# A change to a kernel

A Trainium2 kernel in raw Bass. Each change is traced through the code before it is run; then its result is given, and at the end why.

## The inputs

The reference program's inputs, by name, type and shape:

~~~text
x: float32 [4, 512, 256]
ctx_1024: float32 [4, 64, 256]
L0_attn_lambdas: float32 [6, 1, 1, 256]
L0_attn_k_A: float32 [256, 64]
L0_attn_k_B: float32 [64, 256]
L0_attn_g_A: float32 [256, 128]
L0_attn_g_B: float32 [128, 256]
L0_attn_w_A: float32 [256, 64]
L0_attn_w_B: float32 [64, 256]
L0_attn_w_miu: float32 [1, 1, 256]
L0_attn_a_A: float32 [256, 64]
L0_attn_a_B: float32 [64, 256]
L0_attn_a_time: float32 [1, 1, 256]
L0_attn_x_A: float32 [256, 192]
L0_attn_x_B: float32 [6, 32, 256]
L0_attn_x_miu: float32 [1, 1, 256]
L0_attn_x_time: float32 [4, 64]
L0_attn_gn_gamma: float32 [256]
L0_attn_gn_beta: float32 [256]
L0_attn_rW: float32 [256, 256]
L0_attn_kW: float32 [256, 256]
L0_attn_vW: float32 [256, 256]
L0_attn_oW: float32 [256, 256]
L0_xattn_Wq: float32 [16, 256, 16]
L0_xattn_bq: float32 [16, 16]
L0_xattn_Wk: float32 [16, 256, 16]
L0_xattn_bk: float32 [16, 16]
L0_xattn_Wv: float32 [16, 256, 16]
L0_xattn_bv: float32 [16, 16]
L0_xattn_Wo: float32 [256, 256]
L0_xattn_bo: float32 [256]
L0_ffn_Wg: float32 [256, 8]
L0_ffn_bg: float32 [8]
L0_ffn_W1: float32 [8, 256, 1024]
L0_ffn_W2: float32 [8, 256, 1024]
L0_ffn_W3: float32 [8, 1024, 256]
L1_attn_in_proj_w: float32 [4, 256, 1024]
L1_attn_conv_w: float32 [4, 512, 4]
L1_attn_conv_b: float32 [4, 512]
L1_attn_x_proj_w: float32 [4, 512, 48]
L1_attn_dt_proj_w: float32 [4, 16, 512]
L1_attn_dt_proj_b: float32 [4, 512]
L1_attn_A_log: float32 [4, 512, 16]
L1_attn_D: float32 [4, 512]
L1_attn_out_proj_w: float32 [4, 512, 256]
L1_attn_ln_w: float32 [4, 256]
L1_attn_ln_b: float32 [4, 256]
L1_xattn_fm_w: float32 [16, 16]
L1_xattn_fm_b: float32 [16]
L1_xattn_fc_w: float32 [256, 512]
L1_xattn_fc_b: float32 [256]
L1_ffn_ln1_g: float32 [256]
L1_ffn_ln1_b: float32 [256]
L1_ffn_w1: float32 [1024, 256]
L1_ffn_b1: float32 [1024]
L1_ffn_ln2_g: float32 [1024]
L1_ffn_ln2_b: float32 [1024]
L1_ffn_w2: float32 [256, 1024]
L1_ffn_b2: float32 [256]
~~~

## The kernel

This version passes the check below. Parts that the changes do not touch are left out, as marked.

~~~python
from contextlib import ExitStack
import numpy as np
import concourse.bass as bass
from concourse import mybir
F32 = mybir.dt.float32
BF16 = mybir.dt.bfloat16
U32 = mybir.dt.uint32
I32 = mybir.dt.int32
ALU = mybir.AluOpType
ACT = mybir.ActivationFunctionType
AX = mybir.AxisListType
ds, ts = bass.ds, bass.ts
P = 128
B, T, D = 4, 512, 256
TOK = B * T
NT = TOK // P
TPB = T // P
DC = D // P
LN_EPS = 1e-5
class Steps:
    def __init__(self, sem, names, before=0):
        self.sem, self.names, self.next, self.before = sem, names.split(), 0, before
# ... lines 23 to 27 left out
    def at(self, name, turn=0):
        return self.sem, (turn + self.before) * len(self.names) + self.names.index(name) + 2
# ... lines 30 to 34 left out
    def sb(name, shape, dt=F32):
        return ctx.enter_context(nc.sbuf_tensor(name, shape, dt))
# ... lines 37 to 41 left out
def hold(eng, m, at):
    eng.wait_ge(*at)
    eng.sem_inc(m.passed, 1)
# ... lines 45 to 52 left out
    sb, pb, sem = memory(nc, ctx)
    m = Shared()
    m.x = sb("x", [P, NT, D])
    m.ident = sb("ident", [P, P])
# ... lines 57 to 64 left out
    sb, pb, sem = memory(nc, ctx)
# ... lines 66 to 74 left out
    at = np.arange(width)
    out[:, at, :, at] = vectors.transpose(2, 0, 1)
    return out
def layout(inputs):
# ... lines 79 to 92 left out
    a["xattn_WoT"] = np.ascontiguousarray(a["L0_xattn_Wo"].T.reshape(16, 16, D).transpose(1, 0, 2).reshape(D, D))
    a["feature_map"] = np.ascontiguousarray(np.tile(a["L1_xattn_fm_w"].T, (8, 1)))
    a["feature_bias"] = np.ascontiguousarray(np.tile(a["L1_xattn_fm_b"], 8).reshape(P, 1))
    a["feature_bias_row"] = np.ascontiguousarray(np.tile(a["L1_xattn_fm_b"], 16))
    a["feature_out"] = np.ascontiguousarray(a["L1_xattn_fc_w"].T)
    for n in ("w1", "w2"):
        a[f"ffn_{n}_transposed"] = np.ascontiguousarray(a[f"L1_ffn_{n}"].T)
# ... lines 100 to 104 left out
def shape_constants():
    s, t = np.arange(P)[:, None] % 32, np.arange(32)[None, :]
    masks = []
    for w in (32, 16, 8):
        same = (s // w == t // w) & (s % w < w // 2) & (t % w >= w // 2)
        masks.append(np.stack([same, same], 1))
    same = s // 4 == t // 4
    masks.append(np.stack([same & (s < t), same & (s <= t)], 1))
    level = np.stack(masks, 1)
    level = np.repeat(level[:, :, None], 2, axis=2).reshape(P, 4, P)
    return {
        "carry_bound": np.tile(np.where((np.arange(NT) % TPB == TPB - 1)[:, None], 0.0, [[-3.4e38, 3.4e38]]).astype(np.float32), (P, 1, 1)),
        "up_to": np.triu(np.ones((P, P), np.float32)),
        "first_tile": np.tile((np.arange(NT) != 0).astype(np.float32), (P, 8, 1)),
# ... lines 119 to 125 stand in the diff
LN_VECTOR, LN_SCALAR = "lnstats lnmean lneps lnrstd lnout", "lnsqrt"
class ln_buffers:
    def __init__(self, sb, name, n):
        self.n = n
        self.stats, self.mv = sb(f"{name}_stats", [P, n, 6]), sb(f"{name}_mv", [P, n, 2])
        self.sd, self.rstd = sb(f"{name}_sd", [P, n]), sb(f"{name}_rstd", [P, n])
def ln_vector(nc, v, m, dve, act, turn, ln, src, dst, eps=LN_EPS, pre="ln"):
    ln_statistics(nc, v, m, dve, turn, ln, src, eps, pre)
    ln_normalise(nc, v, dve, act, turn, ln, src, dst, pre)
def ln_statistics(nc, v, m, dve, turn, ln, src, eps=LN_EPS, pre="ln"):
    hold(v, m, dve.done(turn))
    for i in range(ln.n):
        s = nc.vector.bn_stats(ln.stats[:, i, :], src(i))
    s.then_inc(*dve(pre + "stats"))
    hold(v, m, dve.at(pre + "stats", turn))
# ... lines 141 to 145 left out
def ln_normalise(nc, v, dve, act, turn, ln, src, dst, pre="ln"):
# ... lines 147 to 149 left out
    for i in range(ln.n):
        s = nc.vector.tensor_scalar(dst(i), src(i), ln.mv[:, i, 0:1], ln.rstd[:, i:i + 1], ALU.subtract, ALU.mult)
# ... lines 152 to 162 left out
H1, N1 = 4, 64
CH = 32
NCH = P // CH
# ... lines 166 to 168 left out
def rwkv_features(nc, g, m):
    with ExitStack() as ctx:
        sb, pb, sem = memory(nc, ctx)
# ... lines 172 to 196 left out
        bank = [pb(f"rf_p{i}", [P, 512]) for i in range(8)]
        mix_in, mixed_in, rw_in, kv_in, ag_in = (sem(f"rf_{n}_in") for n in ("mix", "mixed", "rw", "kv", "ag"))
        ready = sem("rf_ready")
        signal = lambda name, steps: Steps(sem(f"rf_{name}"), steps, 2)
# ... lines 201 to 219 left out
        with nc.Block() as block:
            @block.sync
            def _(sp):
# ... lines 223 to 225 left out
                def chunks(n):
                    return g[n].rearrange("(c p) n -> p c n", p=P)
                xB = g["L0_attn_x_B"].rearrange("a k n -> (a k) n")
                rows(0)
                sp.dma_start(m.ident[:, :], g["identity"]).then_inc(m.consts_in, 16)
                sp.dma_start(vec[:, :], g["rwkv_columns"]).then_inc(mix_in, 16)
                sp.dma_start(xA[:, :, :], chunks("L0_attn_x_A")).then_inc(mix_in, 16)
                sp.dma_start(xB0[:, :], xB[0:P, :]).then_inc(mixed_in, 16)
                sp.dma_start(xB1[:, :], xB[P:192, :]).then_inc(mixed_in, 16)
                sp.dma_start(wT["rW"][:, :, :], chunks("rW_transposed")).then_inc(rw_in, 16)
                sp.dma_start(lowA["w"][:, :, :], chunks("L0_attn_w_A")).then_inc(rw_in, 16)
                sp.dma_start(lowB["w"][:, :], g["L0_attn_w_B"]).then_inc(rw_in, 16)
                sp.dma_start(lowA["k"][:, :, :], chunks("L0_attn_k_A")).then_inc(kv_in, 16)
                sp.dma_start(wT["kW"][:, :, :], chunks("kW_transposed")).then_inc(kv_in, 16)
                sp.dma_start(lowB["k"][:, :], g["L0_attn_k_B"]).then_inc(kv_in, 16)
                sp.dma_start(wT["vW"][:, :, :], chunks("vW_transposed")).then_inc(kv_in, 16)
                rows(1)
                for n in "ag":
                    sp.dma_start(lowA[n][:, :, :], chunks(f"L0_attn_{n}_A")).then_inc(ag_in, 16)
# ... lines 245 to 250 left out
            def _(v):
# ... lines 252 to 313 left out
                def bonus(b):
                    v.wait_ge(*pe_t.at("bonus", b))
                    tsc(m.bonus[:, TPB * b:TPB * b + TPB, :], bank[3][:, 0:TPB * H1].rearrange("p (t h) -> p t h", t=TPB), -1.0, None, ALU.mult).then_inc(*dve_t("bonus"))
# ... lines 317 to 339 left out
            def _(a):
# ... lines 341 to 365 left out
                for b in range(B):
# ... lines 367 to 387 left out
                    for h in range(2):
                        a.wait_ge(*pe.at(f"pv{h}", b))
                        nc.scalar.activation(m.v[:, TPB * b + 2 * h:TPB * b + 2 * h + 2, :], bank[h][:, :].rearrange("p (t n) -> p t n", t=2), ACT.Copy).then_inc(*act(f"v{h}"))
                    a.wait_ge(*pe.at("pa1", b))
                    nc.scalar.activation(low[0:64, :], bank[2][0:64, :], ACT.Copy).then_inc(*act("la"))
# ... lines 393 to 403 left out
                    for h in range(2):
                        a.wait_ge(*pe.at(f"pg{2 + h}", b))
                        nc.scalar.activation(m.g[:, TPB * b + 2 * h:TPB * b + 2 * h + 2, :], bank[h][:, :].rearrange("p (t n) -> p t n", t=2), ACT.Copy).then_inc(*act(f"g{h}"))
# ... lines 407 to 524 left out
def rwkv_scan(nc, g, m):
    LEVELS = [(32, 15), (16, 7), (8, 3), (4, 1)]
    NL = len(LEVELS)
    W2 = DC * P
    HP = range(DC)
    with ExitStack() as ctx:
        sb, pb, sem = memory(nc, ctx)
        dif = sb("rs_dif", [P, NL + 3, W2])
        Ep, Em = sb("rs_Ep", [P, NL + 2, W2]), sb("rs_Em", [P, NL + 1, W2])
        left = sb("rs_left", [P, NL, 2, W2])
        right = sb("rs_right", [P, NL, 2, W2])
        base = sb("rs_base", [P, 3, W2])
        rt = sb("rs_rt", [P, 2, DC, P])
        Eend = sb("rs_Eend", [P, 2, DC * NCH])
# ... lines 539 to 558 stand in the diff
        each = lambda name: " ".join(f"{name}{h}" for h in heads) + " "
        pe = signal("tensor", "tr " + each("lv") + each("q") + " ".join(f"n{h}{k}" for k in range(5) for h in heads) + " rp mn y1")
# ... lines 561 to 567 stand in the diff
        def flat(arr, it):
            return arr[:, ds(it, 1), :, :].rearrange("p o c n -> p (o c n)")
        def later(ap, l):
            width = LEVELS[l][0]
            ap = ap.rearrange("p k (g w) -> p k g w", w=width)
            return ap[:, :, :, width // 2:] if l < LAST else ap
        def level_out(h, l):
            width, n = LEVELS[l][0], 2 * CH if l < LAST else 4 * CH
            return bank[h][:, l * 2 * CH:l * 2 * CH + n].rearrange("p (k g w) -> p k g w", k=4, g=CH // width)
        def rt_of(it):
            return rt[:, ds(it % 2, 1), :, :].rearrange("p o c n -> p (o c) n")
# ... lines 579 to 604 stand in the diff
                def factors(j):
                    a.wait_ge(*dvf.at("dif", j))
                    nc.scalar.activation(Ep[:, :, :], dif[:, 0:NL + 2, :], ACT.Exp).then_inc(*acf("ep"))
                    nc.scalar.activation(Em[:, :, :], dif[:, 2:NL + 3, :], ACT.Exp, scale=-1.0).then_inc(*acf("em"))
                def state_y(it):
                    a.wait_ge(*pes.at("y", it))
                    y = m.y[:, ds(it, 1), :, :].rearrange("p o c (x i) -> p (o c) x i", x=2)
                    for odd, bk in ((0, bank[7]), (1, bank[4])):
                        i = nc.scalar.activation(y[:, :, odd, :], bk[:, 0:P].rearrange("p (c i) -> p c i", c=DC), ACT.Copy)
                    i.then_inc(*acs("y"))
                def body(it, state=True, following=True):
                    a.wait_ge(*pe.at("tr", it))
                    a.wait_ge(*pool.at(f"xa{H1 - 1}", it - 1))
                    nc.scalar.activation(tm[:, 0:2, :], bank[2][:, :].rearrange("p (x n) -> p x n", x=2), ACT.Copy)
                    nc.scalar.activation(tm[:, 2, :], bank[3][:, 0:W2], ACT.Copy).then_inc(*act("tm"))
                    if state:
# ... lines 621 to 632 stand in the diff
                    for q in range(NCH):
                        i = nc.scalar.activation(NN[:, q, :, :], bank[q][:, 0:W2].rearrange("p (h x i) -> p h x i", h=DC, x=2)[:, :, 1, :], ACT.Copy)
                    i.then_inc(*act("nn"))
                factors(0)
                body(0, state=False)
                with a.Fori(1, NT - 1) as it:
                    body(it)
                body(NT - 1, following=False)
                state_y(NT - 1)
            @block.vector
# ... lines 643 to 649 stand in the diff
                for h in heads:
                    nc.vector.memset(full(Ac[h]), 0.0)
                def decay(j):
                    c = dif[:, 1, :]
                    v.wait_ge(*acf.at("em", j - 1))
                    v.wait_ge(*dvf.turns(j))
                    nc.vector.tensor_tensor_scan(c, reset[:, :], flat(m.w, j), 0.0, ALU.mult, ALU.add).then_inc(*dvf("cum"))
                    v.wait_ge(*dvf.at("cum", j))
                    nc.vector.tensor_tensor(dif[:, 0, :], c, flat(m.w, j), ALU.subtract)
                    for row, (width, ref) in enumerate(LEVELS + [(CH, CH - 1)]):
                        cg = c.rearrange("p (n w) -> p n w", w=width)
                        i = nc.vector.tensor_tensor(dif[:, 2 + row, :].rearrange("p (n w) -> p n w", w=width), cg,
                                                    cg[:, :, ref:ref + 1].broadcast_to([P, W2 // width, width]), ALU.subtract)
                    i.then_inc(*dvf("dif"))
                def wide(arr, j, n=W2):
                    return arr[:, ds(j, 1), :, :].rearrange("p o c n -> p o (c n)")[:, :, W2 - n:].broadcast_to([P, NL, n])
                def left_factors(j):
                    v.wait_ge(*acf.at("em", j))
                    v.wait_ge(*pe.at(f"lv{H1 - 1}", j - 1))
                    stt(left[:, :, 0, 1:], Ep[:, 2:, 0:W2 - 1], MAX_FACTOR, wide(m.a, j, W2 - 1), ALU.min, ALU.mult)
# ... lines 670 to 673 left out
                def base_factors(j):
                    nc.vector.tensor_tensor(base[:, AT, :], Ep[:, 0, :], flat(m.a, j), ALU.mult)
                    nc.vector.tensor_tensor(base[:, BT, :], Em[:, NL, :], flat(m.b, j), ALU.mult)
                    nc.vector.tensor_tensor(base[:, KT, :], Em[:, NL, :], flat(m.kk, j), ALU.mult)
                    v.wait_ge(*dve.at("rp", j - 2))
                    nc.vector.tensor_tensor(rt_of(j).rearrange("p c n -> p (c n)"), Ep[:, 1, :], flat(m.r, j), ALU.mult).then_inc(*dvf("base"))
                    v.wait_ge(*dve.at("mt", j - 2))
                    nc.vector.tensor_copy(Eend[:, ds(j % 2, 1), :].rearrange("p o n -> p (o n)"),
                                          Ep[:, 1, :].rearrange("p (n w) -> p n w", w=CH)[:, :, CH - 1]).then_inc(*dvf("end"))
                def state_step(it, q):
# ... lines 684 to 686 left out
                    for po in (0, N1):
                        i = nc.vector.tensor_tensor(S[po:po + N1, q + 1, :, :], bank[5 + po // N1][po:po + N1, 0:P].rearrange("p (c i) -> p c i", c=DC),
                                                    NN[po:po + N1, q, :, :], ALU.add)
                    i.then_inc(*dvs(f"s{q}"))
                def carry(it):
                    v.wait_ge(*pes.at("y", it))
                    v.wait_ge(*dvs.at(f"s{NCH - 1}", it))
                    at = lambda k: bound[:, ds(it, 1), k:k + 1].rearrange("p o n -> p (o n)")
                    nc.vector.tensor_scalar(S[:, 0, :, :], S[:, NCH, :, :], at(0), at(1), ALU.max, ALU.min).then_inc(*dvs("carry"))
                def body(it, state=True, following=True):
                    for h in heads:
                        if state:
                            state_step(it - 1, h)
# ... lines 700 to 706 stand in the diff
                                                      later(levelmask[:, l, :].rearrange("p (k t) -> p k t", k=4), l), level_out(h, l)).then_inc(*dve(f"ac{h}{l}"))
                    if state:
                        carry(it - 1)
# ... lines 710 to 722 stand in the diff
                        base_factors(it + 1)
                    v.wait_ge(*pe.at("mn", it))
                    for q in range(NCH):
                        for hp in HP:
                            n = hp * NCH + q
                            i = stt(MT[:, q, hp, :], eye64[:, :], Eend[:, ds(it % 2, 1), n:n + 1].rearrange("p o n -> p (o n)"),
                                    bank[q][:, hp * P:hp * P + N1], ALU.mult, ALU.add)
# ... lines 730 to 735 left out
                with v.Fori(1, NT - 1) as it:
                    body(it)
                body(NT - 1, following=False)
                for q in range(NCH):
                    state_step(NT - 1, q)
                carry(NT - 1)
            @block.tensor
# ... lines 743 to 750 stand in the diff
                def state_step(it, q):
                    hold(t, m, dvs.at(f"s{q - 1}", it) if q else dvs.at("carry", it - 1))
                    for h in heads:
                        hp, po = half[h]
                        i = mm(bank[5 + h % 2][po:po + N1, hp * N1:(hp + 1) * N1], MT[po:po + N1, q, hp, :], S[po:po + N1, q, hp, :], start=True, stop=True)
                    i.then_inc(*pes(f"s{q}"))
                def state_y(it):
                    for h in heads:
                        hp, po = half[h]
                        for q in range(NCH):
                            s = slice(CH * q, CH * q + CH)
                            i = mm(y_out(h)[s, :], RT[po:po + N1, hp, s], S[po:po + N1, q, hp, :], start=False, stop=h >= 2)
                    i.then_inc(*pes("y"))
                def levels(h):
                    hp, po = half[h]
                    for l in range(NL):
                        for bk in range(2):
                            for q in range(NCH):
                                at = hp * P + CH * q
                                i = mm(level_out(h, l)[CH * q:CH * q + CH, 2 * bk:2 * bk + 2], right[po:po + N1, l, bk, at:at + CH],
                                       later(left[po:po + N1, l, :, at:at + CH], l), start=True, stop=True)
                    i.then_inc(*pe(f"lv{h}"))
                def body(it, state=True):
                    hold(t, m, dvf.at("end", it))
                    hold(t, m, dve.at("mt", it - 1))
                    hold(t, m, act.at("nn", it - 1))
                    for x in range(3):
                        for hp in HP:
                            i = nc.tensor.transpose(bank[2 + x // 2][:, (x % 2) * W2 + hp * P:(x % 2) * W2 + hp * P + P], base[:, x, hp * P:(hp + 1) * P], m.ident[:, :])
                    i.then_inc(*pe("tr"))
                    for h in heads:
                        if state:
                            state_step(it - 1, h)
                        if h == 2:
                            hold(t, m, act.at("tm", it))
                        levels(h)
                    if state:
                        state_y(it - 1)
                    t.wait_ge(*pool.at("vs", it))
# ... lines 790 to 814 stand in the diff
                        for h in heads:
                            hp, po = half[h]
                            hc = slice(h * N1, (h + 1) * N1)
                            o = bank[q][po:po + N1, hp * P:(hp + 1) * P]
                            mm(o[:, 0:N1], W[h][s, :], tm[s, BT, hc], start=True, stop=True)
                            mm(o[:, N1:], tm[s, BT, hc], U[h][s, :], start=True, stop=False)
                            i = mm(o[:, N1:], tm[s, KT, hc], vs[s, hc], start=False, stop=True)
                    i.then_inc(*pe("mn"))
                    t.wait_ge(*dve.at("rp", it))
# ... lines 824 to 831 stand in the diff
                    body(it)
                hold(t, m, dve.at("mt", NT - 1))
                for q in range(NCH):
                    state_step(NT - 1, q)
                state_y(NT - 1)
def rwkv_output(nc, g, m):
    with ExitStack() as ctx:
        sb, pb, sem = memory(nc, ctx)
        oWT = sb("ro_oWT", [P, DC, D])
        gamma, beta = sb("ro_gamma", [P, D]), sb("ro_beta", [P, D])
        NG = TPB * H1
# ... lines 843 to 846 left out
        bank = [pb(f"ro_p{i}", [P, 512]) for i in range(4)]
        weights_in = sem("ro_weights_in")
        signal = lambda name, steps: Steps(sem(f"ro_{name}"), steps, 1)
# ... lines 850 to 852 left out
        with nc.Block() as block:
# ... lines 854 to 859 left out
            def _(po):
                begin(po, pool)
                po.wait_ge(weights_in, 48)
                with po.Fori(0, B) as b:
# ... lines 864 to 870 left out
                    nc.gpsimd.tensor_tensor(full(vb), full(vb), beta[:, :].rearrange("p (o n) -> p o n", o=1).broadcast_to([P, TPB, D]), ALU.add).then_inc(*pool("beta"))
            @block.vector
            def _(v):
# ... lines 874 to 876 left out
                def gated(b):
# ... lines 878 to 883 left out
                    tt(full(z), full(z), gamma[:, :].rearrange("p (o n) -> p o n", o=1).broadcast_to([P, TPB, D]), ALU.mult).then_inc(*dve_z("gamma"))
# ... lines 885 to 934 left out
def cross_attention(nc, g, m):
# ... lines 936 to 939 left out
    with ExitStack() as ctx:
        sb, pb, sem = memory(nc, ctx)
        W = {n: sb(f"ca_W{n}", [P, DC, D]) for n in "qkv"}
# ... lines 943 to 960 left out
        bank = [pb(f"ca_p{i}", [P, 512]) for i in range(8)]
        context_in, weights_in = sem("ca_context_in"), sem("ca_weights_in")
        us = range(UN)
        signal = lambda name, steps: Steps(sem(f"ca_{name}"), steps, 1)
# ... lines 965 to 970 left out
        with nc.Block() as block:
            @block.sync
            def _(sp):
# ... lines 974 to 979 left out
                for dst, src in loads:
                    sp.dma_start(dst, src).then_inc(weights_in, 16)
            n_loads = 16 * 8
            @block.gpsimd
            def _(po):
# ... lines 985 to 990 left out
                def body(b, following=True):
                    for u in us:
# ... lines 993 to 995 left out
                        nc.gpsimd.tensor_tensor(A[:, u % NE, :, :], E[:, u % NE, :, :],
                                                sm[:, u % NE, :].rearrange("p (h o) -> p h o", o=1).broadcast_to([P, HC, SK]), ALU.mult).then_inc(*pool_u(f"nm{u}"))
# ... lines 998 to 1004 left out
            def _(a):
                begin(a, act_h, act_u, act_t)
                def copy_x(b):
# ... lines 1008 to 1011 left out
                    nc.scalar.activation(cT[:, :, :], bank[2][:, 0:D].rearrange("p (c n) -> p c n", c=DC), ACT.Copy).then_inc(*act_h("xT"))
# ... lines 1013 to 1020 left out
                def body(b, tail=True, following=True):
                    def at(u):
                        a.wait_ge(*pe_u.at(f"at{u}", b))
                        tl, c = u // DC, u % DC
                        nc.scalar.activation(aT[:, c, :, tl * P:(tl + 1) * P], bank[6 + u % 2][:, :].rearrange("p (j n) -> p j n", j=NPAIR), ACT.Copy).then_inc(*act_u(f"at{u}"))
# ... lines 1026 to 1051 left out
            def _(v):
# ... lines 1053 to 1055 left out
                def head(b):
# ... lines 1057 to 1066 left out
                    tt(full(Vbd), vv[:, :].rearrange("p (j x k) -> p j x k", j=H2 // 2, x=2),
                       m.headsum[:, :].rearrange("p (o x k) -> p o x k", o=1, k=1).broadcast_to([P, H2 // 2, 2, K2]), ALU.mult).then_inc(*dve_h("vbd"))
                def finish(b):
# ... lines 1070 to 1076 left out
                    tt(xv, xv, bo[:, :].rearrange("p (o n) -> p o n", o=1).broadcast_to([P, TPB, D]), ALU.add).then_inc(*dve_t("bo"))
                    x = lambda i: m.x[:, ds(TPB * b + i, 1), :].rearrange("p o n -> p (o n)")
                    ln_vector(nc, v, m, dve_t, act_t, b, ln, x, x)
                def body(b, tail=True):
                    def wide(t, u):
                        return t[:, u % NE, :].rearrange("p (h o) -> p h o", o=1).broadcast_to([P, HC, SK])
                    def sums(u):
                        v.wait_ge(*act_u.at(f"ex{u}", b))
                        nc.vector.tensor_reduce(sm[:, u % NE, :], E[:, u % NE, :, :], AX.X, ALU.add).then_inc(*dve_u(f"sm{u}"))
                        v.wait_ge(*dve_u.at(f"sm{u}", b))
                        nc.vector.reciprocal(sm[:, u % NE, :], sm[:, u % NE, :]).then_inc(*dve_u(f"rc{u}"))
                    for u in us:
                        v.wait_ge(*pe_u.at(f"sc{u}", b))
                        s = bank[4 + u % 2][:, :].rearrange("p (h s) -> p h s", h=HC)
                        nc.vector.tensor_reduce(mx[:, u % NE, :], s, AX.X, ALU.max).then_inc(*dve_u(f"mx{u}"))
# ... lines 1092 to 1107 left out
            def _(t):
# ... lines 1109 to 1118 left out
                def projections(b):
# ... lines 1120 to 1124 left out
                    product(nc, bank[3][:, 0:D], [(cT[:, c, :], W["v"][:, c, :]) for c in range(DC)]).then_inc(*pe_h("qkv"))
                def body(b, following=True):
                    def at(u):
                        t.wait_ge(*pool_u.at(f"nm{u}", b))
                        if u == 0:
                            t.wait_ge(*dve_t.at("res", b - 1))
                        if u >= 2:
                            t.wait_ge(*act_u.at(f"at{u - 2}", b))
                        for j in range(NPAIR):
                            i = nc.tensor.transpose(bank[6 + u % 2][:, j * P:(j + 1) * P], A[:, u % NE, 2 * j:2 * j + 2, :].rearrange("p h s -> p (h s)"), m.ident[:, :])
                        i.then_inc(*pe_u(f"at{u}"))
# ... lines 1136 to 1175 left out
    sb, pb, sem = memory(nc, ctx)
# ... lines 1177 to 1183 left out
def expert_weights(sp, g, m, e, buf):
    for dst, name in ((m.W12[buf][0], "L0_ffn_W1"), (m.W12[buf][1], "L0_ffn_W2"), (m.W3[buf], "L0_ffn_W3")):
        sp.dma_start(full(dst), g[name][ds(e, 1), :, :].rearrange("o (c p) n -> p (o c) n", p=P)).then_inc(m.w_in[buf], 16)
def moe_route(nc, g, m):
    with ExitStack() as ctx:
        sb, pb, sem = memory(nc, ctx)
# ... lines 1190 to 1200 left out
        before, seq = sb("mr_before", [P, E8, NT]), sb("mr_seq", [P, NT, E8])
# ... lines 1202 to 1204 left out
        bank = [pb(f"mr_p{i}", [P, 512]) for i in range(4)]
# ... lines 1206 to 1214 left out
        with nc.Block() as block:
            @block.sync
            def _(sp):
                for dst, src in ((full(Wg), g["L0_ffn_Wg"].rearrange("(c p) n -> p c n", p=P)), (full(bg), g["L0_ffn_bg"].partition_broadcast(P)),
                                 (full(upto), g["up_to"]), (full(first), g["first_tile"]), (full(expert), g["expert_number"])):
                    sp.dma_start(dst, src).then_inc(weights_in, 16)
                sp.wait_ge(m.zeroed, 1)
                sp.dma_start(m.rows_in.rearrange("(t p) n -> p t n", p=P),
                             m.zero[:, :].rearrange("p (o n) -> p o n", o=1).broadcast_to([P, SLOTS // P, D])).then_inc(m.rows_zero, 16)
# ... lines 1224 to 1262 left out
            def _(v):
# ... lines 1264 to 1267 left out
                with v.Fori(0, B) as b:
                    turn_free(v, m, b, act)
                    v.wait_ge(*pe.at("lg", b))
                    tt(logits[:, ds(TPB * b, TPB), :], bank[2][:, 0:TPB * E8].rearrange("p (t e) -> p t e", t=TPB),
                       bg[:, :].rearrange("p (o e) -> p o e", o=1).broadcast_to([P, TPB, E8]), ALU.add).then_inc(*dve("lg"))
# ... lines 1273 to 1305 left out
                nc.vector.tensor_reduce(full(pos), full(pick), AX.X, ALU.add).then_inc(*dve2("pos"))
# ... lines 1307 to 1325 left out
def moe_experts(nc, g, m):
# ... lines 1327 to 1329 left out
    with ExitStack() as ctx:
        sb, pb, sem = memory(nc, ctx)
# ... lines 1332 to 1338 left out
        bank = [pb(f"me_p{i}", [P, 512]) for i in range(8)]
# ... lines 1340 to 1352 left out
        with nc.Block() as block:
# ... lines 1354 to 1379 left out
            def _(a):
# ... lines 1381 to 1389 left out
                for n in ns:
# ... lines 1391 to 1404 left out
                    nc.scalar.activation(buf[0:CT[2][1], 2, :], bank[7][0:CT[2][1], 0:D], ACT.Copy).then_inc(*act("o"))
# ... lines 1406 to 1464 left out
        sb, pb, sem = memory(nc, ctx)
# ... lines 1466 to 1474 left out
SU, CU = DSTATE // SPLIT, 2
NBUF, NBC = 4, 3
def mamba(nc, g, m):
# ... lines 1478 to 1481 left out
    with ExitStack() as ctx:
        sb, pb, sem = memory(nc, ctx)
        scratch = nc.dram_tensor("mamba_BC", [TURNS, 2 * DSTATE, T], F32, kind="Internal").ap()
# ... lines 1485 to 1508 left out
        bank = [pb(f"mb_p{i}", [P, 512]) for i in range(2)]
# ... lines 1510 to 1515 left out
        each = lambda *names: " ".join(f"{n}{c}" for c in ms for n in names)
        per = lambda *names: " ".join(f"{n}{k}{c}" for k in us for c in "ab" for n in names)
        signal = lambda name, steps, before=2: Steps(sem(f"mb_{name}"), steps, before)
# ... lines 1519 to 1537 left out
        def tiles(turn, i=0, n=TPB):
# ... lines 1539 to 1544 left out
        with nc.Block() as block:
            @block.sync
            def _(sp):
# ... lines 1548 to 1560 left out
                def load_bc(k, it):
                    e = k % HALF
                    src = scratch[it:it + 1, :, :].rearrange("o (x n) t -> (o x) n t", x=2)[:, SU * e:SU * (e + 1), :].partition_broadcast(P)
                    sp.dma_start(full(buffer(k, it)), src).then_inc(bc_in[(UN * it + k) % NBC], 16)
# ... lines 1565 to 1567 left out
                for dst, src in ((full(A), g["L1_attn_A_log"].rearrange("l (c p) n -> p (l c) n", p=P)),
                                 (full(colv), g["mamba_columns"])):
                    sp.dma_start(dst, src).then_inc(all_in, 16)
# ... lines 1571 to 1666 left out
            def _(a):
# ... lines 1668 to 1674 left out
                def copy_u(j, c):
# ... lines 1676 to 1678 left out
                    av(upad[:, c, DCONV - 1:], bank[c % 2][:, :], ACT.Copy).then_inc(*acf(f"u{c}"))
# ... lines 1680 to 1689 left out
                def copy_pr(j):
                    a.wait_ge(*ppf.at("pr", j))
                    a.wait_ge(bc_out, 16 * j)
                    av(pr[:, :], bank[0][0:DTR + 2 * DSTATE, :], ACT.Copy).then_inc(*acf("pr"))
# ... lines 1694 to 1715 left out
                def inputs(it, half):
                    kb, tb = before(half * HALF, it, 1)
                    a.wait_ge(*pof.at("du", it))
                    for c, part in enumerate("ab"):
                        a.wait_ge(*dvs.at(f"bx{kb}{part}", tb))
                        av(du[c][:, :], poly[:, half * CU + c, :], ACT.Copy).then_inc(*acd(f"du{half}{part}"))
# ... lines 1722 to 1899 left out
            def _(t):
                mm = nc.tensor.matmul
# ... lines 1902 to 1933 left out
                def rate(j, cs):
                    for c in cs:
                        t.wait_ge(*acf.at(f"d{c - 2}" if c >= 2 else "pr", j))
                        mm(bank[1 - c % 2][:, :], dt_w[:, c * P:(c + 1) * P], pr[0:DTR, :], start=True, stop=True).then_inc(*ppf(f"d{c}"))
# ... lines 1938 to 1993 left out
def feature_attention(nc, g, m):
# ... lines 1995 to 1999 left out
    with ExitStack() as ctx:
        sb, pb, sem = memory(nc, ctx)
# ... lines 2002 to 2019 left out
        bank = [pb(f"fa_p{i}", [P, 512]) for i in range(8)]
        context_in, weights_in, negated, mapped = sem("fa_context_in"), sem("fa_weights_in"), sem("fa_negated"), sem("fa_mapped")
        us = range(UN)
        signal = lambda name, steps: Steps(sem(f"fa_{name}"), steps, 2)
# ... lines 2024 to 2029 left out
        with nc.Block() as block:
            @block.sync
            def _(sp):
# ... lines 2033 to 2037 left out
                for dst, src in loads:
                    sp.dma_start(dst, src).then_inc(weights_in, 16)
# ... lines 2040 to 2042 left out
            def _(po):
                begin(po, pool_u)
                for b in range(B):
                    for u in us:
# ... lines 2047 to 2049 left out
                        nc.gpsimd.tensor_tensor(A[:, u % NE, :, :], E[:, u % NE, :, :],
                                                sm[:, u % NE, :].rearrange("p (h o) -> p h o", o=1).broadcast_to([P, HC, SK]), ALU.mult).then_inc(*pool_u(f"nm{u}"))
            @block.scalar
            def _(a):
                av = nc.scalar.activation
                begin(a, act_h, act_u, act_t, m.ws_a)
                def copy_x(j):
# ... lines 2057 to 2060 left out
                    av(cT[:, :, :], bank[2][:, 0:D].rearrange("p (c n) -> p c n", c=DC), ACT.Copy).then_inc(*act_h("xT"))
# ... lines 2062 to 2085 left out
                for b in range(B):
                    more = b + 1 < B
                    def at(u):
                        if u == 0:
                            a.wait_ge(*pe_t.at("o", b - 2))
                        a.wait_ge(*pe_u.at(f"at{u}", b))
                        tl, c = u // DC, u % DC
                        av(aT[:, b % 2, c, :, tl * P:(tl + 1) * P], bank[6 + u % 2][:, :].rearrange("p (j n) -> p j n", j=NPAIR), ACT.Copy).then_inc(*act_u(f"at{u}"))
# ... lines 2094 to 2114 left out
            def _(v):
# ... lines 2116 to 2119 left out
                tt(full(F), fm[:, :].rearrange("p (o e) -> p o e", o=1).broadcast_to([P, HC, K2]),
                   hmask[:, :].rearrange("p (h o) -> p h o", o=1).broadcast_to([P, HC, K2]), ALU.mult).then_inc(mapped, 1)
# ... lines 2122 to 2146 left out
                def finish(b):
                    v.wait_ge(*dve_t.at("res", b))
                    xv = m.x[:, TPB * b:TPB * b + TPB, :]
                    tt(xv, xv, fcb[:, :].rearrange("p (o n) -> p o n", o=1).broadcast_to([P, TPB, D]), ALU.add).then_inc(*dve_t("fcb"))
# ... lines 2151 to 2156 left out
                for b in range(B):
# ... lines 2158 to 2160 left out
                    def sums(u):
                        v.wait_ge(*act_u.at(f"ex{u}", b))
                        nc.vector.tensor_reduce(sm[:, u % NE, :], E[:, u % NE, :, :], AX.X, ALU.add).then_inc(*dve_u(f"sm{u}"))
                        v.wait_ge(*dve_u.at(f"sm{u}", b))
                        nc.vector.reciprocal(sm[:, u % NE, :], sm[:, u % NE, :]).then_inc(*dve_u(f"rc{u}"))
                    for u in us:
                        v.wait_ge(*pe_u.at(f"sc{u}", b))
                        s = bank[4 + u % 2][:, :].rearrange("p (h s) -> p h s", h=HC)
                        nc.vector.tensor_reduce(mx[:, u % NE, :], s, AX.X, ALU.max).then_inc(*dve_u(f"mx{u}"))
# ... lines 2170 to 2242 left out
                    def at(u):
                        t.wait_ge(*pool_u.at(f"nm{u}", b))
                        t.wait_ge(*(act_u.at(f"at{u - 2}", b) if u >= 2 else act_u.at(f"at{UN - 2 + u}", b - 1)))
                        for j in range(NPAIR):
                            i = nc.tensor.transpose(bank[6 + u % 2][:, j * P:(j + 1) * P], flat(A[:, u % NE, 2 * j:2 * j + 2, :]), m.ident[:, :])
                        i.then_inc(*pe_u(f"at{u}"))
# ... lines 2249 to 2276 left out
    sb, pb, sem = memory(nc, ctx)
# ... lines 2278 to 2284 left out
def weight_loads(sp, g, m):
    for dst, name in ((m.w1, "ffn_w1_transposed"), (m.w2, "ffn_w2_transposed")):
        sp.dma_start(full(dst), g[name].rearrange("(c p) n -> p c n", p=P)).then_inc(m.w_in, 16)
# ... lines 2288 to 2316 left out
def quantised_ffn(nc, g, m):
    with ExitStack() as ctx:
        sb, pb, sem = memory(nc, ctx)
# ... lines 2320 to 2331 left out
        bank = [pb(f"qf_p{i}", [P, 512]) for i in range(4)]
# ... lines 2333 to 2336 left out
        each = lambda *names: " ".join(f"{n}{q}" for q in tl for n in names)
        groups = lambda *names: " ".join(f"{n}{q}" for n in names for q in tl)
        signal = lambda name, steps: Steps(sem(f"qf_{name}"), steps, 2)
# ... lines 2340 to 2348 left out
        row = lambda n, w: rows[n][:, :].rearrange("p (o n) -> p o n", o=1).broadcast_to([P, TPB, w])
# ... lines 2350 to 2353 left out
        with nc.Block() as block:
            @block.sync
            def _(sp):
                def vectors(landed, names):
                    for n, src in names:
                        sp.dma_start(full(rows[n]), g[f"L1_ffn_{src}"].partition_broadcast(P)).then_inc(landed, 16)
# ... lines 2360 to 2366 left out
            def _(a):
# ... lines 2368 to 2372 left out
                def first_half(j):
# ... lines 2374 to 2378 left out
                    av(h1T[:, :, :].rearrange("p c t -> p (c t)"), tbank[0][:, :], ACT.Copy).then_inc(*act1("h1T"))
# ... lines 2380 to 2395 left out
                def copies(b):
                    for q in tl:
                        a.wait_ge(*pe2.at(f"h2T{q}", b))
                        a.wait_ge(*pe2.at(f"o{q}", b - 1))
                        av(h2T[:, q, :, :].rearrange("p c t -> p (c t)"), tbank[q % 2][:, :], ACT.Copy).then_inc(*acth(f"h2T{q}"))
# ... lines 2401 to 2423 left out
            def _(v):
# ... lines 2425 to 2437 left out
                def affine(dve, j, src, h, mean, inverse, gain, offset):
                    v.wait_ge(*dve.at("rstd", j))
                    for q in tl:
                        stt(h(q), src(q), mean[:, q, 0:1], gain, ALU.subtract, ALU.mult).then_inc(*dve(f"g{q}"))
# ... lines 2442 to 2444 left out
                def largest(dve, j, h, sc):
                    v.wait_ge(*dve.at(f"n{TPB - 1}", j))
                    nc.vector.tensor_reduce(sc["max"][:, :], h, AX.X, ALU.max, apply_absolute_value=True).then_inc(*dve("max"))
# ... lines 2448 to 2531 left out
                nc.vector.tensor_copy(identb[:, :], m.ident[:, :]).then_inc(ident_made, 1)
# ... lines 2533 to 2625 left out
~~~

## The check

Each version is built for the chip and then run in the instruction-level simulator with its race detector on. The run must end, and the outputs must be finite and agree with the reference within bounds. A version can fail by a data race, a semaphore race, a deadlock, NaN or inf, wrong values, a read of memory that it has not written, or a refusal by the build. The simulator fills memory that was never written with NaN and refuses most reads of bytes that still belong to an earlier tile.

## Change 1, to the kernel above

~~~diff
--- before.py
+++ after.py
@@ -119,7 +119,6 @@
         "expert_number": np.tile(np.arange(8, dtype=np.float32), (P, NT, 1)),
         "head_mask": (np.arange(P)[:, None] // 16 == np.arange(8)[None]).astype(np.float32),
         "level_masks": np.ascontiguousarray(level.astype(np.uint32)),
-        "block_mask": np.repeat((np.arange(P)[:, None] // 32 == np.arange(4)[None]).astype(np.float32)[:, :, None], 32, 2),
         "chunk_reset": np.tile((np.arange(256) % 32 != 0).astype(np.float32), (P, 1)),
         "eye_twice": np.tile(np.eye(64, dtype=np.float32), (2, 1)),
     }
@@ -539,20 +538,19 @@
         tm = sb("rs_tm", [P, 3, W2])
         vs = sb("rs_vs", [P, W2])
         Ac = [sb(f"rs_Ac{h}", [P, 2, 2, CH]) for h in range(H1)]
-        Abd = [sb(f"rs_Abd{h}", [P, 4, P]) for h in range(H1)]
-        PQX = [sb(f"rs_PQX{h}", [P, 3 * P]) for h in range(H1)]
+        PQ = [sb(f"rs_PQ{h}", [P, 2, CH]) for h in range(H1)]
+        X = [sb(f"rs_X{h}", [P, 2, N1]) for h in range(H1)]
         RT = sb("rs_RT", [P, DC, P])
         MT, NN = sb("rs_MT", [P, NCH, DC, N1]), sb("rs_NN", [P, NCH, DC, N1])
         S = sb("rs_S", [P, NCH + 1, DC, N1])
         levelmask = sb("rs_levelmask", [P, NL, 4 * CH], U32)
-        blockmask = sb("rs_blockmask", [P, NCH, CH])
         reset = sb("rs_reset", [P, W2])
         zeros = sb("rs_zeros", [P, P])
         bound = sb("rs_bound", [P, NT, 2])
         eye64 = sb("rs_eye64", [P, N1])
         bank = [pb(f"rs_p{i}", [P, 512]) for i in range(8)]
         AT, BT, KT = range(3)
-        BA, BR, KA, KR = range(4)
+        BA, BR, KA, KR = ((x, y) for x in range(2) for y in range(2))
         heads = range(H1)
         LAST = NL - 1
         signal = lambda name, steps: Steps(sem(f"rs_{name}"), steps, 1)
@@ -561,7 +559,7 @@
         dve = signal("vector", " ".join(f"ac{h}{l}" for h in heads for l in range(NL)) + " "
                      + " ".join(f"x{h}{k}" for k in range(5) for h in heads) + " rp mt")
         act = signal("scalar", "tm " + each("q") + " ".join(f"n{h}{k}" for k in range(4) for h in heads) + " nn")
-        pool = signal("pool", "vs " + each("xa") + each("bd"))
+        pool = signal("pool", "vs " + each("xa"))
         dvf, acf = signal("vector_f", "cum dif left right base end"), signal("scalar_f", "ep em")
         pes, dvs, acs = signal("tensor_s", "s0 s1 s2 s3 y"), signal("vector_s", "s0 s1 s2 s3 carry"), signal("scalar_s", "y")
         masks_in = sem("rs_masks_in")
@@ -579,26 +577,19 @@
         with nc.Block() as block:
             @block.sync
             def _(sp):
-                for dst, src in ((levelmask, g["level_masks"]), (blockmask, g["block_mask"]), (reset, g["chunk_reset"]),
+                for dst, src in ((levelmask, g["level_masks"]), (reset, g["chunk_reset"]),
                                  (eye64, g["eye_twice"]), (bound, g["carry_bound"])):
                     sp.dma_start(full(dst), src).then_inc(masks_in, 16)
             @block.gpsimd
             def _(po):
                 begin(po, pool)
-                po.wait_ge(masks_in, 80)
+                po.wait_ge(masks_in, 64)
                 with po.Fori(0, NT) as it:
                     hold(po, m, pe.at("y1", it - 1))
                     nc.gpsimd.tensor_copy(vs[:, :], m.v[:, ds(it, 1), :].rearrange("p o n -> p (o n)")).then_inc(*pool("vs"))
                     hold(po, m, act.at("tm", it))
                     for h in heads:
-                        nc.gpsimd.tensor_copy(PQX[h][:, 2 * P:2 * P + N1], tm[:, AT, h * N1:(h + 1) * N1]).then_inc(*pool(f"xa{h}"))
-                    for h in heads:
-                        po.wait_ge(*dve.at(f"ac{h}{LAST}", it))
-                        nc.gpsimd.tensor_tensor(
-                            Abd[h][:, :, :].rearrange("p m (q t) -> p m q t", q=NCH),
-                            Ac[h][:, :, :, :].rearrange("p x y (o t) -> p (x y) o t", o=1).broadcast_to([P, 4, NCH, CH]),
-                            blockmask[:, :, :].rearrange("p (o q) t -> p o q t", o=1).broadcast_to([P, 4, NCH, CH]),
-                            ALU.mult).then_inc(*pool(f"bd{h}"))
+                        nc.gpsimd.tensor_copy(X[h][:, 0, :], tm[:, AT, h * N1:(h + 1) * N1]).then_inc(*pool(f"xa{h}"))
             @block.scalar
             def _(a):
                 begin(a, act, acf, acs)
@@ -621,12 +612,13 @@
                         state_y(it - 1)
                     for h in heads:
                         a.wait_ge(*pe.at(f"q{h}", it))
-                        nc.scalar.activation(PQX[h][:, P:2 * P], bank[h][:, P:2 * P], ACT.Copy)
-                        nc.scalar.activation(PQX[h][:, 2 * P + N1:], bank[4 + h][:, N1:P], ACT.Copy).then_inc(*act(f"q{h}"))
+                        nc.scalar.activation(PQ[h][:, 1, :], bank[h][:, CH:2 * CH], ACT.Copy)
+                        nc.scalar.activation(X[h][:, 1, :], bank[4 + h][:, N1:P], ACT.Copy).then_inc(*act(f"q{h}"))
                     for k in range(4):
                         for h in heads:
+                            n = 2 if k < 3 else 1
                             a.wait_ge(*pe.at(f"n{h}{k}", it))
-                            nc.scalar.activation(PQX[h][:, 0:2 * P], bank[h][:, 0:2 * P], ACT.Copy).then_inc(*act(f"n{h}{k}"))
+                            nc.scalar.activation(PQ[h][:, 0:n, :], bank[h][:, 0:n * CH].rearrange("p (x t) -> p x t", x=n), ACT.Copy).then_inc(*act(f"n{h}{k}"))
                         if following and k == 1:
                             factors(it + 1)
                     a.wait_ge(*dve.at("mt", it))
@@ -643,7 +635,7 @@
             def _(v):
                 begin(v, dve, dvf, dvs)
                 stt = nc.vector.scalar_tensor_tensor
-                v.wait_ge(masks_in, 80)
+                v.wait_ge(masks_in, 64)
                 nc.vector.memset(left[:, :, 0, 0:1], 0.0)
                 nc.vector.memset(S[:, 0, :, :], 0.0)
                 nc.vector.memset(zeros[:, :], 0.0)
@@ -700,7 +692,6 @@
                         for l in range(NL):
                             if l == 0:
                                 hold(v, m, pe.at(f"lv{h}", it))
-                                hold(v, m, pool.at(f"bd{h}", it - 1))
                             else:
                                 hold(v, m, dve.at(f"ac{h}{l - 1}", it))
                             nc.vector.copy_predicated(later(Ac[h][:, :, :, :].rearrange("p x y t -> p (x y) t"), l),
@@ -710,13 +701,15 @@
                     for k in range(5):
                         for h in heads:
                             v.wait_ge(*pe.at(f"n{h}{k}", it))
-                            X = PQX[h][:, 2 * P:3 * P]
-                            nc.vector.tensor_tensor(X, bank[4 + h][:, 0:P], X, ALU.add).then_inc(*dve(f"x{h}{k}"))
+                            nc.vector.tensor_tensor(X[h][:, :, :], bank[4 + h][:, 0:P].rearrange("p (x i) -> p x i", x=2), X[h][:, :, :], ALU.add).then_inc(*dve(f"x{h}{k}"))
                         if following and k == 0:
                             decay(it + 1)
                     v.wait_ge(*pe.at("rp", it))
                     v.wait_ge(*pes.at("y", it - 1))
-                    nc.vector.tensor_tensor(RT[:, :, :], bank[4][:, 0:W2].rearrange("p (c n) -> p c n", c=DC), rt_of(it), ALU.add).then_inc(*dve("rp"))
+                    for q in range(NCH):
+                        s = slice(CH * q, CH * q + CH)
+                        i = nc.vector.tensor_tensor(RT[:, :, s], bank[4 + q][:, 0:DC * CH].rearrange("p (c n) -> p c n", c=DC), rt_of(it)[:, :, s], ALU.add)
+                    i.then_inc(*dve("rp"))
                     if following:
                         left_factors(it + 1)
                         right_factors(it + 1)
@@ -743,8 +736,11 @@
             def _(t):
                 mm = nc.tensor.matmul
                 begin(t, pe, pes)
-                W = [PQX[h][:, 2 * P:2 * P + N1] for h in heads]
-                U = [PQX[h][:, 2 * P + N1:3 * P] for h in heads]
+                W = [X[h][:, 0, :] for h in heads]
+                U = [X[h][:, 1, :] for h in heads]
+                quads = [slice(CH * q, CH * q + CH) for q in range(NCH)]
+                def chunks(h, kind):
+                    return Ac[h][:, kind[0], kind[1], :]
                 half = [(h // 2, N1 * (h % 2)) for h in heads]
                 def y_out(h):
                     return (bank[4] if h % 2 else bank[7])[:, half[h][0] * N1:(half[h][0] + 1) * N1]
@@ -790,25 +786,36 @@
                     hold(t, m, acs.at("y", it - 1))
                     hold(t, m, dvs.at(f"s{NCH - 1}", it - 1))
                     for h in heads:
-                        t.wait_ge(*pool.at(f"bd{h}", it))
-                        nc.tensor.transpose(bank[h][:, P:2 * P], Abd[h][:, BA, :], m.ident[:, :])
-                        mm(bank[4 + h][:, N1:P], Abd[h][:, KA, :], vs[:, h * N1:(h + 1) * N1], start=True, stop=True).then_inc(*pe(f"q{h}"))
+                        hold(t, m, dve.at(f"ac{h}{LAST}", it))
+                        for s in quads:
+                            mm(bank[h][s, CH:2 * CH], chunks(h, BA)[s, :], m.ident[s, s], start=True, stop=True)
+                        for s in quads:
+                            i = mm(bank[4 + h][s, N1:P], chunks(h, KA)[s, :], vs[s, h * N1:(h + 1) * N1], start=True, stop=True)
+                        i.then_inc(*pe(f"q{h}"))
                     for k in range(5):
                         for h in heads:
                             if k == 0:
-                                t.wait_ge(*act.at(f"q{h}", it))
+                                hold(t, m, act.at(f"q{h}", it))
+                                if h == 0:
+                                    hold(t, m, pool.at(f"xa{H1 - 1}", it))
                             else:
-                                t.wait_ge(*act.at(f"n{h}{k - 1}", it))
-                                t.wait_ge(*dve.at(f"x{h}{k - 1}", it))
-                            Pk = PQX[h][:, 0:P] if k else Abd[h][:, BA, :]
+                                hold(t, m, act.at(f"n{h}{k - 1}", it))
+                                hold(t, m, dve.at(f"x{h}{k - 1}", it))
+                            Pk, Qk = (PQ[h][:, 0, :] if k else chunks(h, BA)), PQ[h][:, 1, :]
+                            if k < 3:
+                                for s in quads:
+                                    mm(bank[h][s, CH:2 * CH], Pk[s, :], Qk[s, :], start=True, stop=True)
                             if k < 4:
-                                mm(bank[h][:, P:2 * P], Pk, PQX[h][:, P:2 * P], start=True, stop=True)
-                                mm(bank[h][:, 0:P], PQX[h][:, P:2 * P], Pk, start=True, stop=True)
-                            mm(bank[4 + h][:, 0:P], Pk, PQX[h][:, 2 * P:3 * P], start=True, stop=True).then_inc(*pe(f"n{h}{k}"))
+                                for s in quads:
+                                    mm(bank[h][s, 0:CH], Qk[s, :], Pk[s, :], start=True, stop=True)
+                            for s in quads:
+                                i = mm(bank[4 + h][s, 0:P], Pk[s, :], X[h][s, :, :].rearrange("p x i -> p (x i)"), start=True, stop=True)
+                            i.then_inc(*pe(f"n{h}{k}"))
                     t.wait_ge(*dve.at(f"x{H1 - 1}4", it))
                     for h in heads:
                         hp, po = half[h]
-                        i = mm(bank[4][po:po + N1, hp * P:(hp + 1) * P], W[h], Abd[h][:, BR, :], start=True, stop=True)
+                        for q, s in enumerate(quads):
+                            i = mm(bank[4 + q][po:po + N1, hp * CH:hp * CH + CH], W[h][s, :], chunks(h, BR)[s, :], start=True, stop=True)
                     i.then_inc(*pe("rp"))
                     for q in range(NCH):
                         s = slice(CH * q, CH * q + CH)
@@ -824,8 +831,10 @@
                     for yb in (bank[7], bank[4]):
                         mm(yb[:, 0:P], zeros[:, :], m.ident[:, :], start=True, stop=False)
                     for h in heads:
-                        mm(y_out(h), Abd[h][:, BR, :], U[h], start=False, stop=False)
-                        i = mm(y_out(h), Abd[h][:, KR, :], vs[:, h * N1:(h + 1) * N1], start=False, stop=False)
+                        for s in quads:
+                            mm(y_out(h)[s, :], chunks(h, BR)[s, :], U[h][s, :], start=False, stop=False)
+                        for s in quads:
+                            i = mm(y_out(h)[s, :], chunks(h, KR)[s, :], vs[s, h * N1:(h + 1) * N1], start=False, stop=False)
                     i.then_inc(*pe("y1"))
                 body(0, state=False)
                 with t.Fori(1, NT) as it:
~~~

### Trace

1. Hunks in order.
 - The constant `block_mask` goes.
 - `Abd` and `PQX` give way to `PQ[h]` [P,2,32] and `X[h]` [P,2,64]; `blockmask` goes; `BA..KR` become index pairs.
 - The pool signal drops `bd`, leaving 5 names.
 - Four mask loads remain, with waits of 64 on Pool and Vector.
 - Pool writes `X[h][:, 0, :]` only.
 - Scalar copies banks h and 4+h into `PQ` and `X`, with n = 1 at k = 3.
 - Vector loses the `bd` hold, adds into `X`, and builds `RT` from four banks 4..7.
 - Tensor works in 32×32 pieces: q, n, rp and y1.

2. Loads: levelmask, reset, eye64 and bound are 4 × 16 = 64, and both printed waits ask for 64. Shrunken buffers need no space sum. `dst, src` no longer names the removed constant.

3. Index pairs. The generator gives (0,0), (0,1), (1,0), (1,1) for BA, BR, KA, KR, the flattening `(x y)` that `Abd` used. The old matrix was block diagonal, block q being `Ac[32q:32q+32, x, y, :]`, and `chunks(h, kind)[s, :]` is that block. Off-block products were zero, so per-chunk products give the same numbers.

4. Who writes `Ac` before the Tensor engine reads it, now that `bd` is gone? Vector memsets it, then runs `copy_predicated`, the last level incrementing `ac{h}{LAST}`. Tensor does `hold(t, m, dve.at(f"ac{h}{LAST}", it))` before that head's first use. Ordered.

5. Can Vector overwrite `Ac` of turn it while Tensor still reads it for rp and y1? At turn it+1, level 0 does `hold(v, m, pe.at(f"lv{h}", it))` with its own turn number. On the Tensor queue lv of turn 1 follows y1 of turn 0, and `y1` is the last name of `pe`. The Trainium skill's TensorE page says that matmuls start and complete in program order, so lv{h} of turn 1 implies that y1 of turn 0 is over. The lost hold on `bd` protected a Pool read that no longer exists.

6. `X` writers. Pool writes half 0 after `act.at("tm", it)`; Scalar's `tm` waits for `pe` tr of that turn, which follows mn and y1 of the previous turn, the last readers. Vector's last write, x34, was awaited by Tensor before rp. Scalar writes half 1 after `pe` q{h}, which is later still. At k = 0 Tensor holds act q{h} for each head and, at h = 0, pool `xa3`; the counter reaches that value only after xa0 to xa2 too. So both halves exist before the moving read `X[h][s, :, :]`. Vector's in-place add waits for n{h}0, which lies behind both.

7. `PQ`: the q copy fills row 1. At k = 0, P is `Ac` and Q is row 1, so row 0 is not read unwritten. Scalar's n{h}0 writes rows 0 and 1 from columns 0:64 after all the products of that head are done. For k = 1 and 2 the same. At k = 3 only columns 0:32 are computed and n = 1 copies row 0; at k = 4 only `Pk` is read. The stale row 1 is not used. The final square of Q was unused in the old code also. Counts: five n steps in `pe`, four in `act`, unchanged.

8. Algebra: `bank[h][s, 32:64]` = BAᵀ·I, the transpose; P' = QᵀP and Q' = PᵀQ, as before. KAᵀ·vs lands in columns 64:128 of bank 4+h, where Scalar reads. The identity slice `m.ident[s, s]` is on the same partitions as its stationary operand.

9. PSUM row tiles. Could two row tiles meet in one bank and quadrant? In q, n and y1, row tile 32q writes output quadrant q, so two row tiles share a bank but never a quadrant; the PSUM page of the Trainium skill measures the collision per bank × quadrant. In rp, row tile q has output at po spanning two quadrants, hence the new placing in `bank[4 + q]`: each bank meets one row tile. h = 0 and h = 2 share a bank with the same row tile q, columns 0:32 and 32:64.

10. Are banks 4..7 free at rp? `t.wait_ge(*dve.at(f"x{H1 - 1}4", it))` is Vector's last read of those banks, x04 to x24 being counted before it. The states in banks 5 and 6 were read by `s3` of the previous turn, held before q; Scalar's y read of banks 7 and 4 was held too. After rp, Vector reads all four banks and only its fourth add increments `rp`; Tensor waits for it before the zeroing matmuls of banks 7 and 4. Next turn's `state_step` into 5 and 6 comes after that wait. No overlap.

11. `RT`: trip q reads `bank[4+q][:, 0:64]` as (c 2, n 32) and writes `RT[:, :, 32q:32q+32]`. For h = 3 (hp 1, po 64) and q = 2, Tensor wrote partitions 64:128, columns 32:64 of bank 6, matching c = 1. All 128 partitions are covered. `rt_of(it)` has shape [P, 2, 128], so the slice is legal. The two waits, pe rp and pes y of the previous turn, still stand before the four adds.

12. y1: the zeroing matmul with start=True covers 128 partitions and columns 0:128, setting the bits; quadrant pieces with start=False add. `y_out(0)` is bank 7 columns 0:64, `y_out(2)` columns 64:128; odd heads use bank 4. A full-height matmul is followed by 32-row matmuls into the same bank with no wait. Does that collide? The skill's measurement concerns different row tiles of one tiling mode; it does not say about full against 32. A 32-row piece needs row groups that the full matmul occupies, and the order is program order. This leaves a small doubt.

13. Banks 0..3 at q and n: level outputs are read by copy_predicated up to ac{h}3, held per head. Rewriting bank h at k waits for act n{h}{k-1}; bank 4+h waits for dve x{h}{k-1}. At mn all are drained, since k = 4 held act n{h}3.

14. Waiting cycle? Tensor q waits for Vector ac, which waits for lv issued earlier on Tensor; Vector's carry needs y of the previous turn, issued before q. Pool's vs waits for y1 of the turn before. Turn 0 uses state=False, and the last body has the same names. No cycle. Unseen lines 684–686 and 730–735 cannot be checked for removed names.

15. Operands: start partitions 0, 32, 64 and 96 with K = 32 are legal by the skill's tile rule; Vector adds take one PSUM input each; Pool touches SBUF only.

16. Forecast: no fault stands. The riskiest new access is the rp write into banks 4..7 beside earlier users, closed by the wait on `x34` before it and on `dve` rp after it. The remaining doubt is the mixed tile sizes in y1.

Verdict before the run: it passes the check (chance of passing: 86 in 100).

### Result

The version passed the check. It also gave the right result on a Trainium2 chip.

## Why change 1 passed

A near version failed with a data race:

~~~text
PsumBankConflict: PSUM bank conflict (core 0): PE WRITE(rs_p4) and the earlier PE WRITE(rs_p4) both use PSUM bank 4, partitions 0-31, and nothing orders them: the earlier instruction is PE instruction #631 and engine PE is only synchronized with PE instructions through #630. PSUM collision: two Tensor Engine matmuls from different row tiles (stationary operands at SBUF partitions 0 and 32, tiling mode 32x64) write the same PSUM bank quadrant (partitions 0-63 and 0-63) without ordering. The PE array runs different row tiles of one tiling mode concurrently; on trn2 this is NRT error 1004 (PSUM_COLLISION) at 4 or more fp32 columns per matmul and silently wrong sums at 1-2 columns.
[cut]
~~~

From that version to this one:

~~~diff
--- before.py
+++ after.py
@@ -707,5 +707,8 @@
                     v.wait_ge(*pe.at("rp", it))
                     v.wait_ge(*pes.at("y", it - 1))
-                    nc.vector.tensor_tensor(RT[:, :, :], bank[4][:, 0:W2].rearrange("p (c n) -> p c n", c=DC), rt_of(it), ALU.add).then_inc(*dve("rp"))
+                    for q in range(NCH):
+                        s = slice(CH * q, CH * q + CH)
+                        i = nc.vector.tensor_tensor(RT[:, :, s], bank[4 + q][:, 0:DC * CH].rearrange("p (c n) -> p c n", c=DC), rt_of(it)[:, :, s], ALU.add)
+                    i.then_inc(*dve("rp"))
                     if following:
                         left_factors(it + 1)
@@ -813,5 +816,5 @@
                         hp, po = half[h]
                         for q, s in enumerate(quads):
-                            i = mm(bank[4][po:po + N1, hp * P + CH * q:hp * P + CH * q + CH], W[h][s, :], chunks(h, BR)[s, :], start=True, stop=True)
+                            i = mm(bank[4 + q][po:po + N1, hp * CH:hp * CH + CH], W[h][s, :], chunks(h, BR)[s, :], start=True, stop=True)
                     i.then_inc(*pe("rp"))
                     for q in range(NCH):
~~~

The easiest place to break was the rp product. Its contraction is now split into row tiles (`W[h][s, :]`, K = 32 at partitions 0, 32, 64, 96), while each output `[po:po + N1, ...]` still spans two quadrants. The deciding rule is in the skill's PSUM page and the message: two matmuls from different row tiles of one tiling mode must not write one bank × quadrant unordered.

The line that keeps it right is `mm(bank[4 + q][po:po + N1, hp * CH:hp * CH + CH], ...)`: each row tile has its own bank, and heads 0 and 2 meet there with the same row tile. Vector then gathers `RT` from banks 4 to 7.

The near version wrote `bank[4][po:po + N1, hp * P + CH * q:...]`. Its message names two writes of `rs_p4` from partitions 0 and 32, mode 32x64, partitions 0-63. Of the products into bank 4, only rp has that shape, so the pair is likely head 0, q 0 and 1. Disjoint columns did not help.

The kernel before the change used one K = 128 product per head for rp, so rp had no row tiles. In q, n and y1, tile q writes only quadrant q; mn uses `bank[q]`.

The near version on a chip is not run here; the message gives error 1004.

The trace in hindsight. The forecast was right. No step that the forecast rests on is false, but step 1 is wrong to count rp among the 32×32 pieces: its stationary `W[h][s, :]` is 32×64, the mode in the message. Step 9 decided it: it saw that rp outputs span two quadrants and that `bank[4 + q]` gives each bank one row tile, which is exactly what the near version lacked. Step 16 named the rp write as the riskiest access but credited the `x34` and `rp` waits; those guard Vector's reads, and the bank choice guards the row tiles. Step 12's doubt, a full-height zeroing matmul before 32-row pieces, raised nothing in the simulator, and the chip run gave the right result. Step 14 left two hidden ranges unchecked; the build accepted them.

To carry over. When a matmul's contraction is split into 32-row tiles, check for each output which quadrants it spans, and give different row tiles of one tiling mode that share a quadrant separate PSUM banks, unless a wait or an explicit drain orders them; disjoint columns are not enough.
